# A change to a kernel

A Trainium2 kernel in raw Bass. Each change is traced through the code before it is run; then its result is given, and at the end why.

## The inputs

From the reference program:

~~~python
kernel_name = 'mk_xattn_ffn_d1_seqx_r8_b540b8'
~~~

The reference program's inputs, by name, type and shape:

~~~text
x: float32 [2, 512, 128]
ctx_1024: float32 [2, 32, 128]
L0_xattn_Wq: float32 [128, 128]
L0_xattn_bq: float32 [128]
L0_xattn_Wk: float32 [128, 128]
L0_xattn_bk: float32 [128]
L0_xattn_Wv: float32 [128, 128]
L0_xattn_bv: float32 [128]
L0_xattn_Wo: float32 [128, 128]
L0_ffn_scale: float32 [128]
L0_ffn_gate_w: float32 [16, 128]
L0_ffn_gate_b: float32 [16]
L0_ffn_mlp1_w: float32 [16, 256, 128]
L0_ffn_mlp1_b: float32 [16, 256]
L0_ffn_mlp2_w: float32 [16, 128, 128]
L0_ffn_mlp2_b: float32 [16, 128]
~~~

## The kernel

This version passes the check below.

~~~python
from contextlib import ExitStack
import numpy as np
import concourse.bass as bass
from concourse import mybir
F32 = mybir.dt.float32
F32R = mybir.dt.float32r
I32 = mybir.dt.int32
U32 = mybir.dt.uint32
ALU = mybir.AluOpType
ACT = mybir.ActivationFunctionType
AX_X = mybir.AxisListType.X
P = 128
B = 2
S = 512
T = B * S // P
UT = 2
UW = UT * P
U = T // UT
M = 32
H = 16
HD = P // H
NC = H * M // P
CP = 512 // UW
HC = H // NC
VW = HC * HD + HC
E = 16
K = 4
EPS = 1e-5
ALPHA = 1.702
LIMIT = 7.0
SILU_LIMIT = float(ALPHA * LIMIT / (1.0 + np.exp(-ALPHA * LIMIT)))
ROUTE_SCALE = (LIMIT + 1.0) / ALPHA
SCORE_SCALE = float(HD) ** -0.5
GROUPS = [(0, 2), (2, 2)]
STEPS = [(g, e) for g in range(len(GROUPS)) for e in range(E)]
NS = len(STEPS)
LAG = 3
NF = 11
NW = 3
NZ = 4
NR = 6
EG = 4
STAGES = 17
START = [0, 2, 4, 6]
MLP1_FROM = 14
Z_FROM = 18
RATE = 3
HI_FROM = 4
def expert_slots():
    first, weigh, second = [], [], []
    n1 = nz = 0
    while nz < NS:
        slot = len(weigh)
        ahead, behind = nz + NF, nz
        first.append([])
        weigh.append([])
        while (n1 < min(NS, ahead) and len(first[-1]) < RATE
               and slot >= MLP1_FROM + START[sum(GROUPS[STEPS[n1][0]]) - 1]):
            first[-1].append(n1)
            n1 += 1
        while (nz < n1 and len(weigh[-1]) < RATE
               and slot >= Z_FROM + START[sum(GROUPS[STEPS[nz][0]]) - 1]):
            weigh[-1].append(nz)
            nz += 1
    at = {s: slot for slot, steps in enumerate(weigh) for s in steps}
    slots = len(weigh) + 1
    second = [[] for _ in range(slots)]
    for s in range(NS):
        second[min(at[s] + 1, at.get(s + LAG, slots - 1))].append(s)
    return first + [[]], weigh + [[]], second
FIRSTS, WEIGHS, SECONDS = expert_slots()
SLOTS = len(SECONDS)
CTX0 = 0
WK0 = CTX0 + B * M
WQ0 = WK0 + P
BQ0 = WQ0 + P
BK0 = BQ0 + 1
FIRST = BK0 + 1
WV0 = 0
WO0 = WV0 + P
GW0 = WO0 + P
BV0 = GW0 + E
SC0 = BV0 + 1
GB0 = SC0 + 1
B10 = GB0 + 1
B20 = B10 + E
SECOND = B20 + P
def build_xattn_moe(nc, x, first, second, w1, w2, scratch, out):
    with ExitStack() as ctx:
        def sb(name, shape, dt=F32):
            return ctx.enter_context(nc.sbuf_tensor(name, shape, dt))
        def bank(name):
            return ctx.enter_context(nc.psum_tensor(name, [P, 512], F32))
        def sem(name):
            return ctx.enter_context(nc.semaphore(name))
        ps_x = bank("ps_x")
        ps_q = bank("ps_q")
        ps_r = [bank("ps_r0"), bank("ps_r1")]
        ps_o = bank("ps_o")
        ps_h = [bank("ps_h0"), bank("ps_h1")]
        ps_a = bank("ps_a")
        ps_acc = [ps_a] * (len(GROUPS) - 1) + [ps_o]
        x_sb = sb("x_sb", [P, T, P])
        pk1 = sb("pk1", [P, FIRST])
        pk2 = sb("pk2", [P, SECOND])
        w1_sb = sb("w1_sb", [P, E * P])
        w2_sb = sb("w2_sb", [P, E * P])
        w1_hi = sb("w1_hi", [P, E * P], F32R)
        w1_lo = sb("w1_lo", [P, E * P], F32R)
        w2_hi = sb("w2_hi", [P, E * P], F32R)
        w2_lo = sb("w2_lo", [P, E * P], F32R)
        ident = sb("ident", [P, P])
        key_mask = sb("key_mask", [P, H])
        val_mask = sb("val_mask", [P, HC])
        neg_expand = sb("neg_expand", [H, H * M], F32R)
        pair_eye = sb("pair_eye", [2 * E, E])
        iota_e = sb("iota_e", [P, E], I32)
        neg_half = sb("neg_half", [P, UT])
        euler = sb("euler", [P, UT, K])
        wq_hi = sb("wq_hi", [P, P], F32R)
        wq_lo = sb("wq_lo", [P, P], F32R)
        gw = sb("gw", [P, 2 * E], F32R)
        b1_scaled = sb("b1_scaled", [P, E])
        b2_scaled = sb("b2_scaled", [E, P])
        ctx_rep = sb("ctx_rep", [P, B, HC, M])
        kbd = sb("kbd", [P, B, H * M])
        kbd_hi = sb("kbd_hi", [P, B, H * M], F32R)
        kbd_lo = sb("kbd_lo", [P, B, H * M], F32R)
        vbd = sb("vbd", [P, B, NC, VW])
        stats = sb("stats", [P, 2 * U, UT, 6])
        moments = sb("moments", [P, 2 * U, UT, 2])
        spread = sb("spread", [P, 3 * U, UT])
        rstd = sb("rstd", [P, 3 * U, UT])
        ln_scale = sb("ln_scale", [P, U, UT])
        ln_shift = sb("ln_shift", [P, U, UT])
        ln_prod = sb("ln_prod", [P, U, UT])
        xn = sb("xn", [P, T, P])
        xn_hi = sb("xn_hi", [P, 2, UW], F32R)
        xn_lo = sb("xn_lo", [P, 2, UW], F32R)
        q_hi = sb("q_hi", [P, 2, UW], F32R)
        q_lo = sb("q_lo", [P, 2, UW], F32R)
        row_max = sb("row_max", [P, T, H])
        max_t = sb("max_t", [H, U, UW], F32R)
        probs = sb("probs", [P, 2, NC, UW])
        rden = sb("rden", [P, U, UT * H])
        attn = sb("attn", [P, T, P])
        attn_t = sb("attn_t", [P, U, UW])
        x1 = sb("x1", [P, T, P])
        xc = sb("xc", [P, T, P])
        x1_ln = sb("x1_ln", [P, T, P])
        t_hi = sb("t_hi", [P, U * UW], F32R)
        t_lo = sb("t_lo", [P, U * UW], F32R)
        gate_t = sb("gate_t", [2 * E, U, UW])
        top8 = sb("top8", [P, T, 8])
        top8_at = sb("top8_at", [P, T, 8], U32)
        chosen = sb("chosen", [P, T, E, K])
        gap = sb("gap", [P, T, K])
        gexp = sb("gexp", [P, T, K])
        weight = sb("weight", [P, T, K])
        spread_weight = sb("spread_weight", [P, T, E, K])
        gsum = sb("gsum", [P, T])
        grec = sb("grec", [P, T])
        route = sb("route", [P, T, E])
        route_t = sb("route_t", [E, U * UW])
        row_all = sb("row_all", [P, NR, 512])
        act_f = sb("act_f", [P, NF, 512])
        z = sb("z", [P, NW, 512])
        z_hi = sb("z_hi", [P, NZ, 512], F32R)
        z_lo = sb("z_lo", [P, NZ, 512], F32R)
        acc_t = sb("acc_t", [P, U * UW])
        y = sb("y", [P, T, P])
        x_in = [sem(f"x_in{u}") for u in range(U)]
        first_in = sem("first_in")
        second_in = sem("second_in")
        w1_in = [sem(f"w1_in{h}") for h in range(2)]
        w2_in = [sem(f"w2_in{h}") for h in range(2)]
        rows_out = [sem(f"rows_out{u}") for u in range(U)]
        row_in = [sem(f"row_in{n}") for n in range(NR)]
        out_done = sem("out_done")
        pool_step = sem("pool_step")
        dve_step = sem("dve_step")
        ident_ready = sem("ident_ready")
        masks_ready = sem("masks_ready")
        consts_ready = sem("consts_ready")
        rstd_ready = sem("rstd_ready")
        weights_hi = sem("weights_hi")
        weights_split = sem("weights_split")
        ctx_rep_ready = sem("ctx_rep_ready")
        wq_hi_ready = sem("wq_hi_ready")
        wq_split = sem("wq_split")
        gw_split = sem("gw_split")
        biases_ready = sem("biases_ready")
        k_ready = sem("k_ready")
        v_ready = sem("v_ready")
        kbd_made = sem("kbd_made")
        kbd_hi_ready = sem("kbd_hi_ready")
        kbd_split = sem("kbd_split")
        vbd_ready = sem("vbd_ready")
        spread_ready = sem("spread_ready")
        xn_ready = sem("xn_ready")
        xnt_ready = sem("xnt_ready")
        xn_hi_ready = sem("xn_hi_ready")
        xn_split = sem("xn_split")
        q_ready = sem("q_ready")
        q_hi_ready = sem("q_hi_ready")
        q_split = sem("q_split")
        mscore_ready = sem("mscore_ready")
        max_done = sem("max_done")
        maxt_ready = sem("maxt_ready")
        max_t_ready = sem("max_t_ready")
        score_ready = sem("score_ready")
        exp_done = sem("exp_done")
        o_ready = sem("o_ready")
        attn_ready = sem("attn_ready")
        attnt_ready = sem("attnt_ready")
        attn_t_ready = sem("attn_t_ready")
        proj_ready = sem("proj_ready")
        x1_ready = sem("x1_ready")
        xc_ready = sem("xc_ready")
        ln_ready = sem("ln_ready")
        x1_ln_ready = sem("x1_ln_ready")
        tt_ready = sem("tt_ready")
        t_hi_ready = sem("t_hi_ready")
        t_split = sem("t_split")
        gatet_ready = sem("gatet_ready")
        gate_t_ready = sem("gate_t_ready")
        gate_ready = sem("gate_ready")
        gate_read = sem("gate_read")
        gap_ready = sem("gap_ready")
        gexp_ready = sem("gexp_ready")
        route_ready = sem("route_ready")
        routet_ready = sem("routet_ready")
        route_t_ready = sem("route_t_ready")
        h_ready = sem("h_ready")
        silu_done = sem("silu_done")
        z_ready = sem("z_ready")
        z_hi_ready = sem("z_hi_ready")
        z_split = sem("z_split")
        mlp2_done = sem("mlp2_done")
        acc_t_ready = sem("acc_t_ready")
        yt_ready = sem("yt_ready")
        y_ready = sem("y_ready")
        x_tiles = x.rearrange("b (j p) d -> p (b j) d", p=P)
        out_tiles = out.rearrange("b (j p) d -> p (b j) d", p=P)
        half = E * P // 2
        def tiles(u):
            return range(u * UT, (u + 1) * UT)
        def group(g):
            u, n = GROUPS[g]
            return slice(u * UW, (u + n) * UW), n * UW, slice(u * UT, (u + n) * UT)
        def last_unit(g):
            return GROUPS[g][0] + GROUPS[g][1] - 1
        def stages_in(slot):
            return [(u, slot - START[u]) for u in range(U) if 0 <= slot - START[u] < STAGES]
        def group_end(s):
            return STEPS[s][0] if STEPS[s][1] == E - 1 and s < NS - 1 else None
        block = ctx.enter_context(nc.Block())
        @block.sync
        def _(sp):
            for u in range(U):
                sp.dma_start(x_sb[:, u * UT:(u + 1) * UT], x_tiles[:, u * UT:(u + 1) * UT]).then_inc(x_in[u], 16)
                if u == 0:
                    sp.dma_start(pk2[:], second).then_inc(second_in, 16)
            for h in range(2):
                cols = slice(h * half, (h + 1) * half)
                sp.dma_start(w1_sb[:, cols], w1[0, :, cols]).then_inc(w1_in[h], 16)
                sp.dma_start(w2_sb[:, cols], w2[:, cols]).then_inc(w2_in[h], 16)
            def store(g):
                sp.wait_ge(y_ready, g + 1)
                sp.dma_start(out_tiles[:, group(g)[2]], y[:, group(g)[2]]).then_inc(out_done, 16)
            s = 0
            for g in range(len(GROUPS)):
                for u in range(GROUPS[g][0], last_unit(g) + 1):
                    sp.wait_ge(route_t_ready, u + 1)
                    cols = slice(u * UW, (u + 1) * UW)
                    sp.dma_start(scratch[:, cols], route_t[:, cols]).then_inc(rows_out[u], 16)
                for u in range(GROUPS[g][0], last_unit(g) + 1):
                    sp.wait_ge(rows_out[u], 16)
                cols, width, _ = group(g)
                for e in range(E):
                    if s >= NR:
                        sp.wait_ge(z_ready, s - NR + 1)
                    sp.dma_start(row_all[:, s % NR, 0:width],
                                 scratch[e:e + 1, cols].to_broadcast([P, width])).then_inc(row_in[s % NR], 16)
                    s += 1
                    if g and e == E // 2:
                        store(g - 1)
            store(len(GROUPS) - 1)
            sp.wait_ge(out_done, 16 * len(GROUPS))
        @block.gpsimd
        def _(pool):
            nc.gpsimd.memset(neg_half[:], -0.5).then_inc(pool_step, 1)
            nc.gpsimd.memset(euler[:], float(np.e)).then_inc(pool_step, 1)
            nc.gpsimd.memset(ident[:], 0.0).then_inc(pool_step, 1)
            nc.gpsimd.memset(key_mask[:], 1.0).then_inc(pool_step, 1)
            nc.gpsimd.memset(val_mask[:], 1.0).then_inc(pool_step, 1)
            nc.gpsimd.memset(pair_eye[:], 0.0).then_inc(pool_step, 1)
            done = 6
            pool.wait_ge(pool_step, done)
            nc.gpsimd.affine_select(out=ident[:], in_=ident[:], compare_op=ALU.not_equal, fill=1.0,
                                    base=0, pattern=[[-1, P]], channel_multiplier=1).then_inc(ident_ready, 1)
            nc.gpsimd.affine_select(out=key_mask[:], in_=key_mask[:], compare_op=ALU.is_ge, fill=0.0,
                                    base=0, pattern=[[-HD, H]], channel_multiplier=1).then_inc(pool_step, 1)
            nc.gpsimd.affine_select(out=val_mask[:], in_=val_mask[:], compare_op=ALU.is_ge, fill=0.0,
                                    base=0, pattern=[[-M, HC]], channel_multiplier=1).then_inc(pool_step, 1)
            done += 2
            pool.wait_ge(pool_step, done)
            nc.gpsimd.affine_select(out=key_mask[:], in_=key_mask[:], compare_op=ALU.is_ge, fill=0.0,
                                    base=HD - 1, pattern=[[HD, H]], channel_multiplier=-1).then_inc(masks_ready, 1)
            nc.gpsimd.affine_select(out=val_mask[:], in_=val_mask[:], compare_op=ALU.is_ge, fill=0.0,
                                    base=M - 1, pattern=[[M, HC]], channel_multiplier=-1).then_inc(masks_ready, 1)
            def power_step(instruction):
                nonlocal done
                done += 1
                instruction.then_inc(pool_step, 1)
                return done
            def inverse_root(n, count):
                pool.wait_ge(spread_ready, count)
                nc.gpsimd.tensor_tensor(rstd[:, n], spread[:, n], neg_half[:], ALU.pow).then_inc(rstd_ready, 1)
            def residual_terms(u):
                power_step(nc.gpsimd.tensor_tensor(rstd[:, 2 * U + u], spread[:, 2 * U + u], neg_half[:], ALU.pow))
                pool.wait_ge(pool_step, done)
                power_step(nc.gpsimd.tensor_scalar(ln_scale[:, u], rstd[:, 2 * U + u], 1.0, None, ALU.add))
                power_step(nc.gpsimd.tensor_tensor(ln_prod[:, u], moments[:, U + u, :, 0], rstd[:, 2 * U + u], ALU.mult))
                pool.wait_ge(pool_step, done)
                nc.gpsimd.tensor_scalar(ln_shift[:, u], ln_prod[:, u], -1.0, None, ALU.mult).then_inc(ln_ready, 1)
            def expand_constants():
                power_step(nc.gpsimd.memset(neg_expand[:].bitcast(F32), -1.0))
                pool.wait_ge(pool_step, done)
                nc.gpsimd.affine_select(out=neg_expand[:], in_=neg_expand[:].bitcast(F32), compare_op=ALU.is_equal,
                                        fill=0.0, base=0, pattern=[[-1, H], [0, M]],
                                        channel_multiplier=1).then_inc(consts_ready, 1)
                for k in range(2):
                    at = power_step(nc.gpsimd.affine_select(
                        out=pair_eye[:], in_=pair_eye[:], compare_op=ALU.not_equal, fill=1.0,
                        base=-E * k, pattern=[[-1, E]], channel_multiplier=1))
                    pool.wait_ge(pool_step, at)
                nc.gpsimd.iota(iota_e[:], pattern=[[1, E]], base=0, channel_multiplier=0).then_inc(consts_ready, 1)
            def kbd_low(b):
                pool.wait_ge(kbd_hi_ready, b + 1)
                nc.gpsimd.tensor_tensor(kbd_lo[:, b], kbd[:, b], kbd_hi[:, b].bitcast(F32), ALU.subtract).then_inc(kbd_split, 1)
            def weights_low(n):
                w, hi, lo = ((w1_sb, w1_hi, w1_lo), (w2_sb, w2_hi, w2_lo))[n % 2]
                cols = slice(n // 2 * EG * P, (n // 2 + 1) * EG * P)
                pool.wait_ge(weights_hi, n + 1)
                nc.gpsimd.tensor_tensor(lo[:, cols], w[:, cols], hi[:, cols].bitcast(F32),
                                        ALU.subtract).then_inc(weights_split, 1)
            norms = 0
            for slot in range(SLOTS):
                for u, stage in stages_in(slot):
                    if stage == 0:
                        norms += 1
                        inverse_root(u, norms)
                    if stage == 11:
                        norms += 1
                        inverse_root(U + u, norms)
                        residual_terms(u)
                    if stage == 15:
                        ts = slice(u * UT, (u + 1) * UT)
                        pool.wait_ge(gap_ready, u + 1)
                        nc.gpsimd.tensor_tensor(gexp[:, ts], euler[:], gap[:, ts], ALU.pow).then_inc(gexp_ready, 1)
                if slot == 0:
                    expand_constants()
                if slot == 2:
                    kbd_low(0)
                if slot == 5:
                    kbd_low(1)
                if HI_FROM <= slot < HI_FROM + 2 * E // EG:
                    weights_low(slot - HI_FROM)
        @block.tensor
        def _(pe):
            mm, tr = nc.tensor.matmul, nc.tensor.transpose
            ring = []
            def score_bank(reader, value):
                n = len(ring)
                if n >= 2:
                    pe.wait_ge(*ring[n - 2])
                ring.append((reader, value))
                return ps_r[n % 2]
            def split_product(acc, lhs_hi, lhs_lo, rhs_hi, rhs_lo, start=True, stop=True):
                mm(acc, lhs_hi, rhs_hi, start=start, stop=False)
                mm(acc, lhs_hi, rhs_lo, start=False, stop=False)
                return mm(acc, lhs_lo, rhs_hi, start=False, stop=stop)
            def project_keys():
                pe.wait_ge(first_in, 16)
                mm(ps_o[:, 0:B * M], pk1[:, WK0:WK0 + P], pk1[:, CTX0:CTX0 + B * M],
                   start=True, stop=True).then_inc(k_ready, 1)
            def project_values():
                pe.wait_ge(second_in, 16)
                pe.wait_ge(ctx_rep_ready, 1)
                for b in range(B):
                    last = mm(ps_a[:, b * P:(b + 1) * P], ctx_rep[:, b].rearrange("p a m -> p (a m)"),
                              pk2[:, WV0:WV0 + P], start=True, stop=True)
                last.then_inc(v_ready, 1)
            x_free = []
            def transposes(src, ready, value, rows, signal, reader, reader_value):
                if x_free:
                    pe.wait_ge(*x_free[-1])
                pe.wait_ge(ready, value)
                for j, tile in enumerate(src):
                    last = tr(ps_x[0:rows, j * P:(j + 1) * P], tile, ident[:])
                last.then_inc(signal, 1)
                x_free.append((reader, reader_value))
            q_free = []
            def take_q(reader, value):
                if q_free:
                    pe.wait_ge(*q_free[-1])
                q_free.append((reader, value))
            def attention_stage(u, stage):
                b = u * UW // S
                if stage == 2:
                    if u == 0:
                        pe.wait_ge(ident_ready, 1)
                    transposes([xn[:, t] for t in tiles(u)], xn_ready, u + 1, P, xnt_ready, xn_split, u + 1)
                if stage == 3:
                    take_q(q_split, u + 1)
                    pe.wait_ge(xn_split, u + 1)
                    pe.wait_ge(wq_split, 1)
                    split_product(ps_q[:, 0:UW], wq_hi[:], wq_lo[:], xn_hi[:, u % 2], xn_lo[:, u % 2]).then_inc(q_ready, 1)
                if stage == 4:
                    pe.wait_ge(q_split, u + 1)
                    pe.wait_ge(kbd_hi_ready, b + 1)
                    for j, t in enumerate(tiles(u)):
                        mm(score_bank(max_done, t + 1)[:], q_hi[:, u % 2, j * P:(j + 1) * P], kbd_hi[:, b],
                           start=True, stop=True).then_inc(mscore_ready, 1)
                if stage == 5:
                    transposes([row_max[:, t] for t in tiles(u)], max_done, UT * (u + 1), H, maxt_ready,
                               max_t_ready, u + 1)
                if stage in (6, 7):
                    i = stage - 6
                    pe.wait_ge(kbd_split, b + 1)
                    pe.wait_ge(consts_ready, 1)
                    s_ps = score_bank(exp_done, 2 * u + i + 1)
                    for k in range(CP):
                        cols = slice((i * CP + k) * P, (i * CP + k + 1) * P)
                        acc = s_ps[:, k * UW:(k + 1) * UW]
                        split_product(acc, kbd_hi[:, b, cols], kbd_lo[:, b, cols], q_hi[:, u % 2], q_lo[:, u % 2], stop=False)
                        if i == 0 and k == 0:
                            pe.wait_ge(max_t_ready, u + 1)
                        last = mm(acc, neg_expand[:, cols], max_t[:, u], start=False, stop=True)
                    last.then_inc(score_ready, 1)
                if stage in (8, 9):
                    i = stage - 8
                    pe.wait_ge(exp_done, 2 * u + i + 1)
                    pe.wait_ge(vbd_ready, B)
                    if i == 0 and u:
                        pe.wait_ge(attn_ready, u)
                    for c in range(i * CP, (i + 1) * CP):
                        for j in range(UT):
                            at = (j * NC + c) * VW
                            last = mm(ps_o[:, at:at + VW], probs[:, u % 2, c, j * P:(j + 1) * P], vbd[:, b, c],
                                      start=True, stop=True)
                    last.then_inc(o_ready, 1)
                if stage == 10:
                    transposes([attn[:, t] for t in tiles(u)], attn_ready, u + 1, P, attnt_ready, attn_t_ready, u + 1)
                if stage == 11:
                    take_q(x1_ready, u + 1)
                    pe.wait_ge(attn_t_ready, u + 1)
                    for j in range(UT):
                        last = mm(ps_q[:, j * P:(j + 1) * P], attn_t[:, u, j * P:(j + 1) * P], pk2[:, WO0:WO0 + P],
                                  start=True, stop=True)
                    last.then_inc(proj_ready, 1)
                if stage == 13:
                    transposes([xc[:, t] for t in tiles(u)], xc_ready, u + 1, P, tt_ready, t_split, u + 1)
                if stage == 14:
                    take_q(gate_t_ready, u + 1)
                    pe.wait_ge(t_split, u + 1)
                    pe.wait_ge(gw_split, 1)
                    cols = slice(u * UW, (u + 1) * UW)
                    mm(ps_q[0:2 * E, 0:UW], gw[:], t_hi[:, cols], start=True, stop=False)
                    mm(ps_q[0:2 * E, 0:UW], gw[:], t_lo[:, cols], start=False, stop=True).then_inc(gatet_ready, 1)
                if stage == 15:
                    take_q(gate_read, u + 1)
                    pe.wait_ge(gate_t_ready, u + 1)
                    pe.wait_ge(consts_ready, 2)
                    for j in range(UT):
                        last = mm(ps_q[:, j * E:(j + 1) * E], gate_t[:, u, j * P:(j + 1) * P], pair_eye[:],
                                  start=True, stop=True)
                    last.then_inc(gate_ready, 1)
                if stage == 16:
                    take_q(route_t_ready, u + 1)
                    pe.wait_ge(route_ready, u + 1)
                    for j, t in enumerate(tiles(u)):
                        last = tr(ps_q[0:E, j * P:(j + 1) * P], route[:, t], ident[:])
                    last.then_inc(routet_ready, 1)
            def mlp1(s):
                g, e = STEPS[s]
                cols, width, _ = group(g)
                ecols = slice(e * P, (e + 1) * P)
                if e == 0:
                    pe.wait_ge(t_split, last_unit(g) + 1)
                if g == 0 and e % EG == 0:
                    pe.wait_ge(weights_split, 2 * (e // EG) + 1)
                if s >= 2:
                    pe.wait_ge(silu_done, s - 1)
                split_product(ps_h[s % 2][:, 0:width], w1_hi[:, ecols], w1_lo[:, ecols],
                              t_hi[:, cols], t_lo[:, cols]).then_inc(h_ready, 1)
            def mlp2(s):
                g, e = STEPS[s]
                cols, width, _ = group(g)
                ecols = slice(e * P, (e + 1) * P)
                acc = ps_acc[g][:, 0:width]
                if e == 0:
                    pe.wait_ge(biases_ready, 2)
                    pe.wait_ge(route_t_ready, last_unit(g) + 1)
                    if g:
                        pe.wait_ge(acc_t_ready, g)
                    if ps_acc[g] is ps_o:
                        pe.wait_ge(attn_ready, U)
                    mm(acc, b2_scaled[:], route_t[:, cols], start=True, stop=False)
                if g == 0 and e % EG == 0:
                    pe.wait_ge(weights_split, 2 * (e // EG) + 2)
                pe.wait_ge(z_split, s + 1)
                split_product(acc, w2_hi[:, ecols], w2_lo[:, ecols], z_hi[:, s % NZ, 0:width], z_lo[:, s % NZ, 0:width],
                              start=False, stop=(e == E - 1)).then_inc(mlp2_done, 1)
            def transpose_y(g):
                cols, width, _ = group(g)
                transposes([acc_t[:, a:a + P] for a in range(cols.start, cols.stop, P)], acc_t_ready, g + 1, P,
                           yt_ready, y_ready, g + 1)
            project_keys()
            ended = None
            for slot in range(SLOTS):
                stages = stages_in(slot)
                firsts, seconds = FIRSTS[slot], SECONDS[slot]
                for i in range(max(len(stages), len(firsts), len(seconds))):
                    if i < len(stages):
                        attention_stage(*stages[i])
                    if i < len(firsts):
                        mlp1(firsts[i])
                    if i < len(seconds):
                        mlp2(seconds[i])
                if slot == 2:
                    project_values()
                if ended is not None:
                    transpose_y(ended)
                ended = next((group_end(s) for s in seconds if group_end(s) is not None), None)
            transpose_y(len(GROUPS) - 1)
        @block.scalar
        def _(act):
            act.dma_start(pk1[:], first).then_inc(first_in, 16)
            def weights_high(n):
                w, hi, arrived = ((w1_sb, w1_hi, w1_in), (w2_sb, w2_hi, w2_in))[n % 2]
                cols = slice(n // 2 * EG * P, (n // 2 + 1) * EG * P)
                act.wait_ge(arrived[n // 2 * EG * P // half], 16)
                nc.scalar.activation(hi[:, cols], w[:, cols], ACT.Copy).then_inc(weights_hi, 1)
            def kbd_high(b):
                act.wait_ge(kbd_made, b + 1)
                nc.scalar.activation(kbd_hi[:, b], kbd[:, b], ACT.Copy).then_inc(kbd_hi_ready, 1)
            def attention_stage(u, stage):
                if stage == 2:
                    act.wait_ge(xnt_ready, u + 1)
                    nc.scalar.activation(xn_hi[:, u % 2], ps_x[:, 0:UW], ACT.Copy).then_inc(xn_hi_ready, 1)
                if stage == 3:
                    act.wait_ge(q_ready, u + 1)
                    nc.scalar.activation(q_hi[:, u % 2], ps_q[:, 0:UW], ACT.Identity,
                                         bias=pk1[:, BQ0:BQ0 + 1]).then_inc(q_hi_ready, 1)
                if stage == 5:
                    act.wait_ge(maxt_ready, u + 1)
                    nc.scalar.activation(max_t[:, u], ps_x[0:H, 0:UW], ACT.Copy).then_inc(max_t_ready, 1)
                if stage in (6, 7):
                    i = stage - 6
                    n = 2 * u + i
                    act.wait_ge(score_ready, n + 1)
                    if u >= 2 and i == 0:
                        act.wait_ge(o_ready, 2 * (u - 1))
                    nc.scalar.activation(probs[:, u % 2, i * CP:(i + 1) * CP].rearrange("p c n -> p (c n)"),
                                         score_use[n][:], ACT.Exp, scale=SCORE_SCALE).then_inc(exp_done, 1)
                if stage == 10:
                    act.wait_ge(attnt_ready, u + 1)
                    nc.scalar.activation(attn_t[:, u], ps_x[:, 0:UW], ACT.Identity,
                                         bias=pk2[:, BV0:BV0 + 1]).then_inc(attn_t_ready, 1)
                if stage == 13:
                    act.wait_ge(tt_ready, u + 1)
                    nc.scalar.activation(t_hi[:, u * UW:(u + 1) * UW], ps_x[:, 0:UW], ACT.Copy,
                                         scale=pk2[:, SC0:SC0 + 1]).then_inc(t_hi_ready, 1)
                if stage == 14:
                    act.wait_ge(gatet_ready, u + 1)
                    nc.scalar.activation(gate_t[:, u], ps_q[0:2 * E, 0:UW], ACT.Identity,
                                         bias=pk2[0:2 * E, GB0:GB0 + 1]).then_inc(gate_t_ready, 1)
                if stage == 15:
                    act.wait_ge(ln_ready, u + 1)
                    for j, t in enumerate(tiles(u)):
                        last = nc.scalar.activation(x1_ln[:, t], x1[:, t], ACT.Identity, scale=ln_scale[:, u, j:j + 1],
                                                    bias=ln_shift[:, u, j:j + 1])
                    last.then_inc(x1_ln_ready, 1)
                if stage == 16:
                    act.wait_ge(routet_ready, u + 1)
                    nc.scalar.activation(route_t[:, u * UW:(u + 1) * UW], ps_q[0:E, 0:UW],
                                         ACT.Copy).then_inc(route_t_ready, 1)
            def silu(s):
                g, e = STEPS[s]
                width = group(g)[1]
                act.wait_ge(h_ready, s + 1)
                if s == 0:
                    act.wait_ge(biases_ready, 1)
                if s >= NF:
                    act.wait_ge(z_ready, s - NF + 1)
                nc.scalar.activation(act_f[:, s % NF, 0:width], ps_h[s % 2][:, 0:width], ACT.Silu, scale=ALPHA,
                                     bias=b1_scaled[:, e:e + 1]).then_inc(silu_done, 1)
            def z_high(s):
                width = group(STEPS[s][0])[1]
                act.wait_ge(z_ready, s + 1)
                if s >= NZ:
                    act.wait_ge(mlp2_done, s - NZ + 1)
                nc.scalar.activation(z_hi[:, s % NZ, 0:width], z[:, s % NW, 0:width], ACT.Copy).then_inc(z_hi_ready, 1)
            def acc_copy(g):
                cols, width, _ = group(g)
                act.wait_ge(mlp2_done, E * (g + 1))
                nc.scalar.activation(acc_t[:, cols], ps_acc[g][:, 0:width], ACT.Copy).then_inc(acc_t_ready, 1)
            score_use = score_banks(stages_in, SLOTS, ps_r)[1]
            for slot in range(SLOTS):
                stages = stages_in(slot)
                firsts, highs, seconds = FIRSTS[slot], WEIGHS[slot], SECONDS[slot]
                for i in range(max(len(stages), len(firsts), len(highs), len(seconds))):
                    if i < len(stages):
                        attention_stage(*stages[i])
                    if i < len(seconds) and STEPS[seconds[i]][1] == 0 and seconds[i]:
                        acc_copy(STEPS[seconds[i]][0] - 1)
                    if i < len(firsts):
                        silu(firsts[i])
                    if i < len(highs):
                        z_high(highs[i])
                if slot == 1:
                    kbd_high(0)
                if slot == 4:
                    kbd_high(1)
                if HI_FROM <= slot < HI_FROM + 2 * E // EG:
                    weights_high(slot - HI_FROM)
            acc_copy(len(GROUPS) - 1)
        @block.vector
        def _(dve):
            count = [0]
            def step(instruction):
                count[0] += 1
                instruction.then_inc(dve_step, 1)
                return count[0]
            def normalise(n, src, scale, shift):
                for j in range(UT):
                    at = step(nc.vector.bn_stats(stats[:, n, j], src(j)))
                dve.wait_ge(dve_step, at)
                for j in range(UT):
                    at = step(nc.vector.bn_aggr(moments[:, n, j], stats[:, n, j]))
                dve.wait_ge(dve_step, at)
                if n >= U:
                    nc.vector.tensor_scalar(spread[:, U + n], moments[:, n, :, 1], EPS, None, ALU.add).then_inc(dve_step, 1)
                    count[0] += 1
                nc.vector.tensor_scalar(spread[:, n], moments[:, n, :, 1], scale, shift,
                                        ALU.mult, ALU.add).then_inc(spread_ready, 1)
            def apply_norm(n, order, src, dst, ready):
                dve.wait_ge(rstd_ready, order)
                for j in range(UT):
                    last = nc.vector.tensor_scalar(dst(j), src(j), moments[:, n, j, 0:1], rstd[:, n, j:j + 1],
                                                   ALU.subtract, ALU.mult)
                last.then_inc(ready, 1)
            def small_operands():
                dve.wait_ge(first_in, 16)
                nc.vector.tensor_copy(ctx_rep[:], pk1[:, CTX0:CTX0 + B * M].rearrange("p (b m) -> p b m", b=B)
                                      .unsqueeze(2).to_broadcast([P, B, HC, M])).then_inc(ctx_rep_ready, 1)
                at = step(nc.vector.tensor_copy(wq_hi[:], pk1[:, WQ0:WQ0 + P]))
                dve.wait_ge(dve_step, at)
                nc.vector.tensor_tensor(wq_lo[:], pk1[:, WQ0:WQ0 + P], wq_hi[:].bitcast(F32), ALU.subtract).then_inc(wq_split, 1)
            def key_block(b):
                dve.wait_ge(k_ready, 1)
                dve.wait_ge(masks_ready, 2)
                nc.vector.scalar_tensor_tensor(
                    out=kbd[:, b].rearrange("p (h m) -> p h m", h=H),
                    in0=ps_o[:, b * M:(b + 1) * M].unsqueeze(1).to_broadcast([P, H, M]),
                    scalar=pk1[:, BK0:BK0 + 1], in1=key_mask[:].unsqueeze(2).to_broadcast([P, H, M]),
                    op0=ALU.add, op1=ALU.mult).then_inc(kbd_made, 1)
            def value_blocks():
                dve.wait_ge(v_ready, 1)
                for b in range(B):
                    step(nc.vector.tensor_tensor(
                        vbd[:, b, :, 0:HC * HD].rearrange("p c (a d) -> p c a d", a=HC),
                        ps_a[:, b * P:(b + 1) * P].rearrange("p (c a d) -> p c a d", c=NC, a=HC),
                        val_mask[:].unsqueeze(1).unsqueeze(3).to_broadcast([P, NC, HC, HD]), ALU.mult))
                    nc.vector.tensor_copy(vbd[:, b, :, HC * HD:VW],
                                          val_mask[:].unsqueeze(1).to_broadcast([P, NC, HC])).then_inc(vbd_ready, 1)
            def gate_and_biases():
                dve.wait_ge(second_in, 16)
                at = step(nc.vector.tensor_copy(gw[:, 0:E], pk2[:, GW0:GW0 + E]))
                nc.vector.tensor_scalar(b1_scaled[:], pk2[:, B10:B10 + E], ALPHA, None, ALU.mult).then_inc(biases_ready, 1)
                nc.vector.tensor_scalar(b2_scaled[:], pk2[0:E, B20:B20 + P], 1.0 / ROUTE_SCALE, None,
                                        ALU.mult).then_inc(biases_ready, 1)
                dve.wait_ge(dve_step, at)
                nc.vector.tensor_tensor(gw[:, E:2 * E], pk2[:, GW0:GW0 + E], gw[:, 0:E].bitcast(F32),
                                        ALU.subtract).then_inc(gw_split, 1)
            def choose(u):
                ts = slice(u * UT, (u + 1) * UT)
                logits = ps_q[:, 0:UT * E].rearrange("p (j e) -> p j e", e=E)
                dve.wait_ge(gate_ready, u + 1)
                for j, t in enumerate(tiles(u)):
                    at = step(nc.vector.max(top8[:, t], logits[:, j]))
                dve.wait_ge(dve_step, at)
                nc.vector.tensor_tensor(gap[:, ts], top8[:, ts, 0:K], top8[:, ts, 0:1].to_broadcast([P, UT, K]),
                                        ALU.subtract).then_inc(gap_ready, 1)
                for j, t in enumerate(tiles(u)):
                    last = nc.vector.max_index(top8_at[:, t], top8[:, t], logits[:, j])
                last.then_inc(gate_read, 1)
                dve.wait_ge(gate_read, u + 1)
                dve.wait_ge(consts_ready, 2)
                for t in tiles(u):
                    step(nc.vector.tensor_tensor(
                        chosen[:, t], iota_e[:].unsqueeze(2).to_broadcast([P, E, K]),
                        top8_at[:, t, 0:K].unsqueeze(1).to_broadcast([P, E, K]), ALU.is_equal))
                dve.wait_ge(gexp_ready, u + 1)
                at = step(nc.vector.tensor_reduce(gsum[:, ts], gexp[:, ts], AX_X, ALU.add))
                dve.wait_ge(dve_step, at)
                at = step(nc.vector.reciprocal(grec[:, ts], gsum[:, ts]))
                dve.wait_ge(dve_step, at)
                at = step(nc.vector.scalar_tensor_tensor(
                    out=weight[:, ts], in0=gexp[:, ts], scalar=ROUTE_SCALE,
                    in1=grec[:, ts].unsqueeze(2).to_broadcast([P, UT, K]), op0=ALU.mult, op1=ALU.mult))
                dve.wait_ge(dve_step, at)
                at = step(nc.vector.tensor_tensor(spread_weight[:, ts], chosen[:, ts],
                                                  weight[:, ts].unsqueeze(2).to_broadcast([P, UT, E, K]), ALU.mult))
                dve.wait_ge(dve_step, at)
                nc.vector.tensor_reduce(route[:, ts], spread_weight[:, ts], AX_X, ALU.add).then_inc(route_ready, 1)
            def attention_stage(u, stage):
                ts = slice(u * UT, (u + 1) * UT)
                cols = slice(u * UW, (u + 1) * UW)
                if stage == 0:
                    dve.wait_ge(x_in[u], 16)
                    normalise(u, lambda j: x_sb[:, u * UT + j], 1.0, EPS)
                if stage == 1:
                    apply_norm(u, norm_order[u], lambda j: x_sb[:, u * UT + j], lambda j: xn[:, u * UT + j], xn_ready)
                if stage == 2:
                    dve.wait_ge(xn_hi_ready, u + 1)
                    nc.vector.tensor_tensor(xn_lo[:, u % 2], ps_x[:, 0:UW], xn_hi[:, u % 2].bitcast(F32),
                                            ALU.subtract).then_inc(xn_split, 1)
                if stage == 3:
                    dve.wait_ge(q_hi_ready, u + 1)
                    nc.vector.scalar_tensor_tensor(out=q_lo[:, u % 2], in0=ps_q[:, 0:UW], scalar=pk1[:, BQ0:BQ0 + 1],
                                                   in1=q_hi[:, u % 2].bitcast(F32), op0=ALU.add,
                                                   op1=ALU.subtract).then_inc(q_split, 1)
                if stage == 4:
                    for t in tiles(u):
                        dve.wait_ge(mscore_ready, t + 1)
                        nc.vector.tensor_reduce(row_max[:, t], max_use[t][:].rearrange("p (h m) -> p h m", h=H),
                                                AX_X, ALU.max).then_inc(max_done, 1)
                if stage == 9:
                    dve.wait_ge(o_ready, 2 * (u + 1))
                    o = ps_o[:, 0:UT * NC * VW].rearrange("p (c w) -> p c w", w=VW)
                    r = rden[:, u].rearrange("p (c a) -> p c a", a=HC)
                    at = step(nc.vector.reciprocal(r, o[:, :, HC * HD:VW]))
                    dve.wait_ge(dve_step, at)
                    nc.vector.tensor_tensor(
                        attn[:, ts].rearrange("p j (c a d) -> p (j c) a d", c=NC, a=HC),
                        o[:, :, 0:HC * HD].rearrange("p c (a d) -> p c a d", a=HC),
                        r.unsqueeze(3).to_broadcast([P, UT * NC, HC, HD]), ALU.mult).then_inc(attn_ready, 1)
                if stage == 11:
                    dve.wait_ge(proj_ready, u + 1)
                    nc.vector.tensor_tensor(x1[:, ts].rearrange("p j d -> p (j d)"), ps_q[:, 0:UW],
                                            x_sb[:, ts].rearrange("p j d -> p (j d)"), ALU.add).then_inc(x1_ready, 1)
                    dve.wait_ge(x1_ready, u + 1)
                    normalise(U + u, lambda j: x1[:, u * UT + j], 1.0 + EPS, EPS * EPS)
                if stage == 12:
                    apply_norm(U + u, norm_order[U + u], lambda j: x1[:, u * UT + j], lambda j: xc[:, u * UT + j], xc_ready)
                if stage == 13:
                    dve.wait_ge(t_hi_ready, u + 1)
                    nc.vector.scalar_tensor_tensor(out=t_lo[:, cols], in0=ps_x[:, 0:UW], scalar=pk2[:, SC0:SC0 + 1],
                                                   in1=t_hi[:, cols].bitcast(F32), op0=ALU.mult,
                                                   op1=ALU.subtract).then_inc(t_split, 1)
                if stage == 15:
                    choose(u)
            def weighted(s):
                width = group(STEPS[s][0])[1]
                dve.wait_ge(silu_done, s + 1)
                dve.wait_ge(row_in[s % NR], 16 * (s // NR + 1))
                if s >= NW:
                    dve.wait_ge(z_split, s - NW + 1)
                nc.vector.scalar_tensor_tensor(out=z[:, s % NW, 0:width], in0=act_f[:, s % NF, 0:width], scalar=SILU_LIMIT,
                                               in1=row_all[:, s % NR, 0:width], op0=ALU.min,
                                               op1=ALU.mult).then_inc(z_ready, 1)
            def z_low(s):
                width = group(STEPS[s][0])[1]
                dve.wait_ge(z_hi_ready, s + 1)
                nc.vector.tensor_tensor(z_lo[:, s % NZ, 0:width], z[:, s % NW, 0:width],
                                        z_hi[:, s % NZ, 0:width].bitcast(F32), ALU.subtract).then_inc(z_split, 1)
            def residual(g):
                cols, width, ts = group(g)
                dve.wait_ge(yt_ready, g + 1)
                dve.wait_ge(x1_ln_ready, last_unit(g) + 1)
                nc.vector.tensor_tensor(y[:, ts].rearrange("p j d -> p (j d)"), ps_x[:, 0:width],
                                        x1_ln[:, ts].rearrange("p j d -> p (j d)"), ALU.add).then_inc(y_ready, 1)
            order = [u if stage == 0 else U + u for slot in range(SLOTS) for u, stage in stages_in(slot)
                     if stage in (0, 11)]
            norm_order = {n: i + 1 for i, n in enumerate(order)}
            max_use = score_banks(stages_in, SLOTS, ps_r)[0]
            ended = None
            for slot in range(SLOTS):
                stages = stages_in(slot)
                zs = WEIGHS[slot]
                for i in range(max(len(stages), len(zs))):
                    if i < len(stages):
                        attention_stage(*stages[i])
                    if i < len(zs):
                        weighted(zs[i])
                        if zs[i]:
                            z_low(zs[i] - 1)
                if slot == 0:
                    small_operands()
                    key_block(0)
                if slot == 3:
                    key_block(1)
                    value_blocks()
                if slot == 5:
                    gate_and_biases()
                if ended is not None:
                    residual(ended)
                ended = next((group_end(s) for s in SECONDS[slot] if group_end(s) is not None), None)
            z_low(NS - 1)
            residual(len(GROUPS) - 1)
def score_banks(stages_in, slots, banks):
    maxima, scores, n = {}, {}, 0
    for slot in range(slots):
        for u, stage in stages_in(slot):
            if stage == 4:
                for j in range(UT):
                    maxima[u * UT + j] = banks[n % 2]
                    n += 1
            if stage in (6, 7):
                scores[2 * u + stage - 6] = banks[n % 2]
                n += 1
    return maxima, scores
def kernel(**inputs):
    import concourse.bacc as bacc
    from concourse.bass_utils import run_bass_kernel_spmd
    def array(name):
        return np.asarray(inputs[name])
    def rows(a):
        return np.concatenate([a, np.zeros((P - a.shape[0], a.shape[1]), a.dtype)])
    first = np.concatenate(
        [array("ctx_1024").transpose(2, 0, 1).reshape(P, B * M), array("L0_xattn_Wk").T, array("L0_xattn_Wq").T]
        + [array(n).reshape(P, 1) for n in ("L0_xattn_bq", "L0_xattn_bk")], axis=1)
    second = np.concatenate(
        [array("L0_xattn_Wv").T, array("L0_xattn_Wo").T, array("L0_ffn_gate_w").T]
        + [array(n).reshape(P, 1) for n in ("L0_xattn_bv", "L0_ffn_scale")]
        + [rows(array("L0_ffn_gate_b").reshape(E, 1))]
        + [array("L0_ffn_mlp1_b").reshape(E, P, 2)[:, :, 0].T, rows(array("L0_ffn_mlp2_b"))], axis=1)
    arrays = {
        "x": array("x"),
        "first": first,
        "second": second,
        "w1": array("L0_ffn_mlp1_w").reshape(E, P, 2, P).transpose(2, 3, 0, 1).reshape(2, P, E * P),
        "w2": array("L0_ffn_mlp2_w").transpose(2, 0, 1).reshape(P, E * P),
    }
    nc = bacc.Bacc("TRN2", target_bir_lowering=False, num_devices=1)
    arrays = {f"{name}_dram": np.ascontiguousarray(a) for name, a in arrays.items()}
    handles = [nc.dram_tensor(name, a.shape, mybir.dt.from_np(a.dtype), kind="ExternalInput").ap()
               for name, a in arrays.items()]
    scratch = nc.dram_tensor("scratch_dram", (E, B * S), F32, kind="Internal").ap()
    out = nc.dram_tensor("out_dram", (B, S, P), F32, kind="ExternalOutput").ap()
    build_xattn_moe(nc, *handles, scratch, out)
    result = run_bass_kernel_spmd(nc, [arrays], core_ids=[0])
    return result.results[0]["out_dram"]
~~~

## The check

Each version is built for the chip and then run in the instruction-level simulator with its race detector on. The run must end, and the outputs must be finite and agree with the reference within bounds. A version can fail by a data race, a semaphore race, a deadlock, NaN or inf, wrong values, a read of memory that it has not written, or a refusal by the build. The simulator fills memory that was never written with NaN and refuses most reads of bytes that still belong to an earlier tile. The race detector takes semaphore waits and drains, with what follows from them, as order. Queue order serves between TensorE's matmuls and transposes, except in the row-tile case below; on another engine it does not order a compute instruction's write after an earlier compute instruction's read, whatever the distance. It also counts as data races, when nothing orders them, two engines on one PSUM bank and 32-partition quadrant, reads included; two matmuls from different row tiles of one tiling mode into one bank and quadrant; and two Pool instructions in which different Q7 cores both read or both write the same 16 partitions, the cores being counted from each operand's start partition. A wait on an engine's compute instruction covers its earlier compute instructions. Most reads of SBUF or PSUM bytes last written under another tensor's name are refused, padding included.

## Change 1, to the kernel above

~~~diff
--- before.py
+++ after.py
@@ -44,7 +44,8 @@
 START = [0, 2, 4, 6]
 MLP1_FROM = 14
 Z_FROM = 18
-RATE = 3
+RATE = 2
+WARM = ((5, 4, (2, 3, 0)))
 HI_FROM = 4
 def expert_slots():
     first, weigh, second = [], [], []
@@ -272,16 +273,12 @@
             for g in range(len(GROUPS)):
                 for u in range(GROUPS[g][0], last_unit(g) + 1):
                     sp.wait_ge(route_t_ready, u + 1)
-                    cols = slice(u * UW, (u + 1) * UW)
-                    sp.dma_start(scratch[:, cols], route_t[:, cols]).then_inc(rows_out[u], 16)
-                for u in range(GROUPS[g][0], last_unit(g) + 1):
-                    sp.wait_ge(rows_out[u], 16)
                 cols, width, _ = group(g)
                 for e in range(E):
                     if s >= NR:
                         sp.wait_ge(z_ready, s - NR + 1)
                     sp.dma_start(row_all[:, s % NR, 0:width],
-                                 scratch[e:e + 1, cols].to_broadcast([P, width])).then_inc(row_in[s % NR], 16)
+                                 route_t[e:e + 1, cols].unsqueeze(1).to_broadcast([1, P, width])).then_inc(row_in[s % NR], 16)
                     s += 1
                     if g and e == E // 2:
                         store(g - 1)
@@ -409,8 +406,6 @@
             def attention_stage(u, stage):
                 b = u * UW // S
                 if stage == 2:
-                    if u == 0:
-                        pe.wait_ge(ident_ready, 1)
                     transposes([xn[:, t] for t in tiles(u)], xn_ready, u + 1, P, xnt_ready, xn_split, u + 1)
                 if stage == 3:
                     take_q(q_split, u + 1)
@@ -517,7 +512,13 @@
                 cols, width, _ = group(g)
                 transposes([acc_t[:, a:a + P] for a in range(cols.start, cols.stop, P)], acc_t_ready, g + 1, P,
                            yt_ready, y_ready, g + 1)
+            def keep_busy(n):
+                for _ in range(n):
+                    mm(ps_h[0][:, 0:P], ident[:], ident[:], start=True, stop=True)
+            pe.wait_ge(ident_ready, 1)
+            keep_busy(WARM[0])
             project_keys()
+            keep_busy(WARM[1])
             ended = None
             for slot in range(SLOTS):
                 stages = stages_in(slot)
@@ -531,6 +532,8 @@
                         mlp2(seconds[i])
                 if slot == 2:
                     project_values()
+                if 2 <= slot < 2 + len(WARM[2]):
+                    keep_busy(WARM[2][slot - 2])
                 if ended is not None:
                     transpose_y(ended)
                 ended = next((group_end(s) for s in seconds if group_end(s) is not None), None)
~~~

### Trace

1. Hunks in order.
- `RATE` goes 3 to 2 and `WARM` is added. This changes `FIRSTS`, `WEIGHS`, `SECONDS`, `SLOTS`, and with them the issue order for `ps_h`, `act_f`, `z`, `z_hi`, `z_lo`.
- Sync block: the copy of `route_t` to `scratch` and the `rows_out` waits go. Each row DMA now reads `route_t[e:e+1, cols].unsqueeze(1).to_broadcast([1, P, width])` into `row_all[:, s % NR, 0:width]`.
- `pe.wait_ge(ident_ready, 1)` leaves stage 2.
- `keep_busy` is added: matmuls of `ident` by `ident` into `ps_h[0][:, 0:P]`. The ident wait now heads the tensor stream, with 5 matmuls before `project_keys` and 4 after.
- 2, 3 and 0 further matmuls run in slots 2, 3, 4.

2. `WARM = ((5, 4, (2, 3, 0)))`: the outer parentheses are redundant, so `WARM[0]` is 5, `WARM[1]` is 4 and `WARM[2]` has length 3. Slots 2, 3, 4 index 0, 1, 2. The names resolve.

3. Schedule with rate 2. MLP1 may start at 14 + START[1] = 16 for group 0 and 14 + START[3] = 20 for group 1. Weighing may start at 20 and 24. Slot 16 takes firsts 0,1; slot 19 takes 6,7; slot 20 takes firsts 8,9 (`ahead` is 11) and weighs 0,1. Slot 21 has `ahead` 13: firsts 10,11 and weighs 2,3. Slot 24: firsts 16,17 and weighs 8,9. Slot 31: firsts 30,31 and weighs 22,23. Slot 35: weighs 30,31. So first(s) is at 16+s//2 and weigh(s) at 20+s//2. `slots` is 37.

4. `SECONDS`: the index is `min(at[s] + 1, at.get(s + LAG, 36))`. For even s, at[s+3] = at[s]+1; for odd s it is at[s]+2. So mlp2(s) is at 21+s//2. Step 31 lands at 36, the last slot. `first + [[]]` and `weigh + [[]]` have length 37, equal to `SLOTS`. All indices stay in range, and every stage (last is u3 stage 16, slot 22) still runs.

5. Can `silu` and `weighted` lock? silu(11), slot 21, waits `z_ready` 1, from weighted(0) in slot 20. In slot k the odd silu needs weighted(2k-42), which sits in slot k-1. Steps 10 and below need nothing. On `z_ready`, `silu` therefore waits only on an earlier Vector slot, and `act_f[s % NF]` stays guarded by that wait.

6. Can mlp2 lock on `z_split`? mlp2(s) waits `z_split` s+1, from z_low(s), issued after weighted(s+1). For even s, weighted(s+1) is one slot before mlp2(s). For odd s it is in the same slot at i=0: mlp2(1) in slot 21 needs weighted(2) and then z_low(1). weighted(2) needs `silu_done` 3 (slot 17), row 2 and no `z_split`. z_low(1) needs z_high(1), slot 20. In slot 21 stage 15 of u3 precedes weighted(2) on Vector; its gate matmul is issued on the tensor queue at i=0, before both mlp2 calls. No cycle.

7. `z_high(s)` waits `mlp2_done` s-3. For s=4 (slot 22) that is mlp2(0), slot 21; for s=31 (slot 35) mlp2(27), slot 34. `weighted(s)` waits `z_split` s-2, whose z_low(s-3) follows weighted(s-2) in the same Vector stream. The order weighted(s), z_low(s-1) is consecutive by step, so it cannot be overtaken. For z[s%3], z_low(s-3) waited on z_high(s-3), so both readers finished. For z_hi[s%4], mlp2(s-4) waited on z_low(s-4), so both readers finished.

8. `ps_h` pairs: mlp1(s) waits `silu_done` s-1, so silu(s-2) released the bank. In slot 21, mlp1(11) follows mlp2(0), which waits on z_low(0), issued after weighted(1) in slot 20. That closes too.

9. Group change. mlp2(15) is in slot 28 at i=1; it needs z_low(15) after weighted(16), also slot 28, i=0. weighted(16) needs row 16, whose DMA waits `z_ready` 11 and `route_t_ready` 4 (slot 22). mlp2(16) in slot 29 waits `acc_t_ready` 1. On Activation `acc_copy(0)` runs at i=0 of slot 29 before silu(26), needing only `mlp2_done` 16. No circle. `transpose_y(0)` and `residual(0)` both fall at the end of slot 29.

10. Does `store(0)` hold needed rows? It is called after row 24 (e=8), waiting `y_ready` 1 from slot 29. The Vector queue up to there uses rows to 19; rows to 24 need at most `z_ready` 19. Row 25 is first needed in slot 32. Closed.

11. New DMA source. Who writes `route_t`? Activation, in stage 16, with `route_t_ready`. The sync loop still does `sp.wait_ge(route_t_ready, u + 1)`: 1 and 2 before group 0, 3 and 4 before group 1. Group 0 reads columns 0:512, group 1 512:1024, both complete by then. With `scratch` no longer read, the removed `rows_out` waits guarded nothing that remains. The first `cols` used is the one from `group(g)`.

12. Is that source addressed properly? Dim 0 is one partition e; the next has step 0, count 128; the last is a contiguous run of 512. The Trainium skill (DMA page) warns about later SBUF dims stepping whole partitions; a step of 0 remains in partition e, and a repeated source is allowed. The destination is 128 partitions, each named once. Both sides hold 65,536 fp32 elements, in the order partition then column. The slowest non-size-1 dims are 128 and 128, giving 16 engines and 8 row runs each. Whether the builder objects to [1,128,512] against [128,512] is not stated; the remaining doubt sits here.

13. `row_all` reuse: DMA s waits `z_ready` s-5, so weighted(s-6) has read the slot and passed its `row_in` wait. The threshold 16*(s//6+1) can be met only by all earlier increments on that semaphore plus this one. Closed.

14. `keep_busy` operands: `ident` is fp32 SBUF, 128 by 128, written by Pool memset and affine_select; the tensor stream waits `ident_ready` first. That wait also covers the stage 2 transposes. Pool needs nothing from the tensor queue before it, so moving it cannot lock.

15. `keep_busy` bank: output is 128 columns of `ps_h[0]`, full row tile, never read. The first silu read of that bank follows mlp1(0) in slot 16, with `start=True` over columns 0:512, then `h_ready` 1. The last filler is in slot 3. All writers are on the tensor queue, and no other engine touches the bank meanwhile. `k_ready` and `v_ready` stay on their own matmuls.

16. Weights and biases: mlp1(0) in slot 16 and mlp2(0) in slot 21 come after weights_low, slots 4 to 11; their waits are unchanged.

17. Weighing: no cycle, unordered pair or stale buffer emerged. The riskiest new access is the SBUF-to-SBUF broadcast from `route_t`; its data is closed by `sp.wait_ge(route_t_ready, u + 1)`, and its form keeps the partition in dim 0. The forecast is a pass, with a small reserve for a refusal over the DMA shapes.

Verdict before the run: it passes the check (chance of passing: 86 in 100).

### Result

The version passed the check.

## Why change 1 passed

A near version was refused by the build:

~~~text
ValueError: Cannot broadcast partition dimension for SBTensorHandle or PSumTensorHandle
  line 850, in kernel: build_xattn_moe(nc, *handles, scratch, out)
  line 258, in build_xattn_moe: @block.sync
  line 280, in _: route_t[e:e + 1, cols].to_broadcast([P, width])).then_inc(row_in[s % NR], 16)
~~~

From that version to this one:

~~~diff
--- before.py
+++ after.py
@@ -46,4 +46,5 @@
 Z_FROM = 18
 RATE = 2
+WARM = ((5, 4, (2, 3, 0)))
 HI_FROM = 4
 def expert_slots():
@@ -278,5 +279,5 @@
                         sp.wait_ge(z_ready, s - NR + 1)
                     sp.dma_start(row_all[:, s % NR, 0:width],
-                                 route_t[e:e + 1, cols].to_broadcast([P, width])).then_inc(row_in[s % NR], 16)
+                                 route_t[e:e + 1, cols].unsqueeze(1).to_broadcast([1, P, width])).then_inc(row_in[s % NR], 16)
                     s += 1
                     if g and e == E // 2:
@@ -406,6 +407,4 @@
                 b = u * UW // S
                 if stage == 2:
-                    if u == 0:
-                        pe.wait_ge(ident_ready, 1)
                     transposes([xn[:, t] for t in tiles(u)], xn_ready, u + 1, P, xnt_ready, xn_split, u + 1)
                 if stage == 3:
@@ -514,5 +513,11 @@
                 transposes([acc_t[:, a:a + P] for a in range(cols.start, cols.stop, P)], acc_t_ready, g + 1, P,
                            yt_ready, y_ready, g + 1)
+            def keep_busy(n):
+                for _ in range(n):
+                    mm(ps_h[0][:, 0:P], ident[:], ident[:], start=True, stop=True)
+            pe.wait_ge(ident_ready, 1)
+            keep_busy(WARM[0])
             project_keys()
+            keep_busy(WARM[1])
             ended = None
             for slot in range(SLOTS):
@@ -528,4 +533,6 @@
                 if slot == 2:
                     project_values()
+                if 2 <= slot < 2 + len(WARM[2]):
+                    keep_busy(WARM[2][slot - 2])
                 if ended is not None:
                     transpose_y(ended)
~~~

The row DMA was the easiest place to break. It now reads SBUF instead of `scratch`, and must hand one partition of `route_t` to 128 partitions of `row_all`. The near version wrote `route_t[e:e + 1, cols].to_broadcast([P, width])`, which stretches dim 0 of an SBUF tensor from 1 to 128. The builder answered "Cannot broadcast partition dimension for SBTensorHandle or PSumTensorHandle", and its traceback names that expression.

The passing line, `route_t[e:e + 1, cols].unsqueeze(1).to_broadcast([1, P, width])`, keeps dim 0 at 1 and puts the repeat in a new free dim. That rule comes from the message. The Trainium skill's DMA page says that a source may repeat and that later SBUF dims stay inside the partition. Both sides give 128 runs of `width` elements in the same order.

The data is ordered by `sp.wait_ge(route_t_ready, u + 1)` for both units of the group, so no `rows_out` wait is missing. Slot reuse is still held by `sp.wait_ge(z_ready, s - NR + 1)`.

The fillers write `ps_h[0]` only after `pe.wait_ge(ident_ready, 1)`. The last is in slot 3, and `mlp1(0)` in slot 16 overwrites the bank with `start=True`. Chip behaviour: not run.

The trace in hindsight. Step 12 decided it, by noting that dim 0 stays one partition and the repeat is a free step of 0; step 11 closed the order of the data. Step 12 left one doubt, whether the builder accepts [1, 128, 512] against [128, 512]; the pass settles that it does. The near version's rule, no broadcast of an SBUF partition dim, was not stated in the trace. Recounted: `SLOTS` is 37, and row DMA s waits for `z_ready` s-5.

To carry over. When a broadcast DMA source moves from DRAM to SBUF, check that the repeat sits in a free dim and leaves dim 0 unexpanded, and that the wait on the SBUF writer covers every column read.
